# A change to a kernel

A Trainium2 kernel in raw Bass for eight cores. Each change is traced through the code before it is run; then its result is given, and at the end why.

## The inputs

From the reference program:

~~~python
kernel_name = 'mk_xattn_ffn_d1_seqx_r2_94c7ef'
~~~

The reference program's inputs, by name, type and shape, before any split over the cores:

~~~text
x: float32 [16, 224, 512]
ctx_1024: float32 [16, 750, 512]
mask_BxS2_ik0: int32 [16, 750]
L0_xattn_Wq: float32 [512, 512]
L0_xattn_bq: float32 [512]
L0_xattn_Wk: float32 [512, 512]
L0_xattn_bk: float32 [512]
L0_xattn_Wv: float32 [512, 512]
L0_xattn_bv: float32 [512]
L0_xattn_Wo: float32 [512, 512]
L0_xattn_bo: float32 [512]
L0_ffn_w_gate: float32 [2048, 512]
L0_ffn_w_up: float32 [2048, 512]
L0_ffn_w_down: float32 [512, 2048]
~~~

## The kernel

This version passes the check below. Parts that the changes do not touch are left out, as marked.

~~~python
from contextlib import ExitStack, contextmanager
import concourse.bass as bass
from concourse import mybir
ALU = mybir.AluOpType
ACT = mybir.ActivationFunctionType
AX = mybir.AxisListType
F32 = mybir.dt.float32
F32R = mybir.dt.float32r
# ... lines 9 to 14 stand in the diff
B = BATCH // CORES
NH, HD = 16, 32
INNER = 2048
KC, IC = H // P, INNER // P
TOK = B * SQ
QT = SQ // 2
TILES = TOK // QT
WIN = 192
CH = WIN // 2
KEYS = B * WIN
STARTS = [SK - WIN, SK - 2 * WIN, SK - 3 * WIN, 0]
OVERLAP = 4 * WIN - SK
NWIN = len(STARTS)
UH = NH // 2
UNITS = B * NH // UH
PAIRS = UH // 2
VC = HD + 1
VP = 3 * VC
ROWS = 3 * HD
AUG = ROWS + 3
FULL = 256
QPAD, KPAD = FULL - SQ, FULL - WIN
QW = UH * SQ + QPAD
SCALE = HD ** -0.5
MASKED = -(2.0 ** 100)
MAGIC = 12582912.0
EPS = 1e-5
NBLK = INNER // 512
FREE = INNER * H // P
CHUNKS = 4
CF = FREE // CHUNKS
PRODUCTS = ((0, 0), (0, 1), (1, 0))
FFN_WEIGHTS = ("gate", "up", "down")
HALF = INNER // 2
LATE_ROOM = 2 * (2 * KC * (H + TOK) + 2 * QW) + 4 * NH * VP
LATE = IC * H + 2 * INNER + 2 * 2 * 512 + 2 * INNER + IC * QT + 2 * 2 * H + 2 * 2 * 2 * KC * QT
EARLY_ROOM = 2 * 2 * QW
EARLY = 2 * 2 * 2 * KC * QT + 2 * H + 2 * H + 2 * KC * QT
def at_least(eng, sem, value):
    if value > 0:
        eng.wait_ge(sem, value)
@contextmanager
def phase_semaphores(nc, tag):
    with ExitStack() as ctx:
        yield lambda name: ctx.enter_context(nc.semaphore(tag + name))
@contextmanager
def cleared_semaphores(nc, tag):
    taken = []
    def sem(name):
        taken.append(nc.alloc_semaphore(name=tag + name))
        return taken[-1]
    yield sem
    nc.all_engine_barrier()
    nc.clear_and_free_semaphores(taken)
    nc.all_engine_barrier()
class Ternary:
    def __init__(self, nc, c, d, ctx):
        sem = lambda n: ctx.enter_context(nc.semaphore("t_" + n))
# ... lines 73 to 79 stand in the diff
            sp.wait_ge(self.done[k], m)
        rows = self.d[FFN_WEIGHTS[m]].rearrange("(a p) n -> p a n", p=P)
        a = rows.shape[1] // CHUNKS
        sp.dma_start(self.c["raw"][:, k * CF:(k + 1) * CF].rearrange("p (a n) -> p a n", a=a),
                     rows[:, k * a:(k + 1) * a]).then_inc(self.loaded[k], 16)
    def magnitude(self, act, m, k, junk):
        at_least(act, self.summed, CHUNKS * m + k)
        act.wait_ge(self.loaded[k], 16 * (m + 1))
        self.nc.scalar.activation(junk, self.c["raw"][:, k * CF:(k + 1) * CF], ACT.Abs,
                                  accum_out=self.c["part"][:, m, k:k + 1]).then_inc(self.summed, 1)
    def total(self, pe, m, out):
        pe.wait_ge(self.summed, CHUNKS * (m + 1))
        self.nc.tensor.matmul(out, self.c["ones"][:], self.c["part"][:, m, :], start=True, stop=True,
                              skip_group_check=True).then_inc(self.totalled, 1)
    def mean(self, dve, m, tot):
        c, nc = self.c, self.nc
        dve.wait_ge(self.totalled, m + 1)
        nc.vector.tensor_reduce(c["wsum"][:, m:m + 1], tot, AX.X, ALU.add).then_inc(self.mean_chain, 1)
        dve.wait_ge(self.mean_chain, 2 * m + 1)
        nc.vector.tensor_scalar(c["wmean"][:, m:m + 1], c["wsum"][:, m:m + 1], 1.0 / (INNER * H), 1e-5,
                                ALU.mult, ALU.max).then_inc(self.mean_chain, 1)
        dve.wait_ge(self.mean_chain, 2 * m + 2)
        nc.vector.reciprocal(c["winv"][:, m:m + 1], c["wmean"][:, m:m + 1]).then_inc(self.inverted, 1)
    def scale(self, eng, ops, m, k):
# ... lines 104 to 120 stand in the diff
                                  bias=self.c["unmagic"][:]).then_inc(self.done[k], 1)
    def ready(self, pe, m):
        for k in range(CHUNKS):
            pe.wait_ge(self.done[k], m + 1)
    def chunk(self, m, k):
        return self.flat(m)[:, k * CF:(k + 1) * CF]
    def flat(self, m):
        return self.c[FFN_WEIGHTS[m]][:].rearrange("p a n -> p (a n)")
class Split:
    def __init__(self, nc, sem, name, raw, parts):
        self.nc, self.raw, self.parts = nc, raw, parts
        self.loaded, self.hi, self.lo = sem(name + "_loaded"), sem(name + "_hi"), sem(name + "_lo")
    def load(self, sp, src):
        sp.dma_start(self.raw, src.rearrange("(c p) n -> p c n", p=P)).then_inc(self.loaded, 16)
    def high(self, act):
        act.wait_ge(self.loaded, 16)
        self.nc.scalar.activation(self.parts[:, 0], self.raw, ACT.Copy).then_inc(self.hi, 1)
    def low(self, eng, ops, k=slice(None)):
        eng.wait_ge(self.hi, 1)
        ops.tensor_tensor(self.parts[:, 1, k], self.raw[:, k], self.parts[:, 0, k].bitcast(F32), ALU.subtract).then_inc(self.lo, 1)
class KeysValues:
    def __init__(self, nc, c, d, sem, room, tag, w, out, pK, pV, general=False):
        sb = lambda n, s, t: room.enter_context(nc.sbuf_tensor(tag + n, s, t))
        self.nc, self.c, self.d, self.w, self.out, self.pK, self.pV = nc, c, d, w, out, pK, pV
        flat = lambda t: t.rearrange("p (c n) -> p c n", c=KC)
        self.general = general
        if general:
            self.ctx = sb("ctx", [P, 2, KC, KEYS], F32R)
            self.wk = self.wv = c["wo"]
            raw = c["up"][:].rearrange("p c n -> p (c n)").bitcast(F32)
            raw_k = raw_v = flat(raw[:, 0:KC * H])
            raw_ctx = flat(raw[:, KC * H:KC * (H + KEYS)])
            staged = [t[0:CH].rearrange("k a t -> k (a t)")[:, 0:H].bitcast(F32) for t in out]
        else:
            self.wk, self.wv = sb("wk", [P, 2, KC, H], F32R)[:], sb("wv", [P, 2, KC, H], F32R)[:]
            self.ctx = sb("ctx", [P, 2, KC, KEYS], F32R)
            raw_k, raw_v = (flat(c["raw"][:, k * CF:(k + 1) * CF]) for k in (1, 2))
# ... lines 158 to 200 left out
    def high_keys(self, act, m, stored=None, before=0):
# ... lines 202 to 204 left out
        self.nc.scalar.activation(self.out[m][:, 0, 0:KEYS], self.pK[m][:, 0:KEYS], ACT.Identity,
                                  bias=self.c["bias"][:, KC + m:KC + m + 1]).then_inc(self.k_hi, 1)
    def low_keys(self, dve, m):
        dve.wait_ge(self.k_hi, m + 1)
        self.nc.vector.scalar_tensor_tensor(out=self.out[m][:, 1, 0:KEYS], in0=self.pK[m][:, 0:KEYS],
                                            scalar=self.c["bias"][:, KC + m:KC + m + 1],
                                            in1=self.out[m][:, 0, 0:KEYS].bitcast(F32),
                                            op0=ALU.add, op1=ALU.subtract).then_inc(self.k_lo, 1)
# ... lines 213 to 218 left out
        for sem, value in others:
# ... lines 220 to 228 left out
    def masked_values(self, act, j):
# ... lines 230 to 233 left out
        self.nc.scalar.activation(self.v32[j % 2], self.pV[j % 2][0:CH, :], ACT.Copy,
                                  scale=self.c["mask_col"][:, self.w, j % 2, j // 2:j // 2 + 1]).then_inc(self.v_taken, 1)
# ... lines 236 to 242 left out
    def middle_part(self, act, j):
        act.wait_ge(self.v_rest, j + 1)
        self.nc.scalar.activation(self.part(j, 1), self.heads(self.v1f[j % 2]), ACT.Copy).then_inc(self.v_mid, 1)
# ... lines 246 to 271 left out
class Projection:
    def __init__(self, nc, c, d, ctx, tern, room, spare):
        sb = lambda n, s, t: room.enter_context(nc.sbuf_tensor("j_" + n, s, t))
        sem = lambda n: ctx.enter_context(nc.semaphore("j_" + n))
        self.nc, self.c, self.d, self.tern = nc, c, d, tern
# ... lines 277 to 290 left out
        chunk = lambda k: c["raw"][:, k * CF:(k + 1) * CF].rearrange("p (c n) -> p c n", c=KC)
# ... lines 292 to 316 left out
    def next_loads(self, sp):
# ... lines 318 to 321 left out
        sp.dma_start(self.c["bias"][:], d["bias"]).then_inc(self.small_loaded, 16)
# ... lines 323 to 370 left out
    def pool_constants(self, pool):
# ... lines 372 to 378 left out
        nc.gpsimd.memset(c["unmagic"][:], -MAGIC).then_inc(self.ident_ready, 1)
# ... lines 380 to 415 left out
    def dve_start(self, dve):
# ... lines 417 to 425 left out
        nc.vector.tensor_scalar(self.veps[:], self.mv[:, :, 1], EPS, None, ALU.add).then_inc(self.veps_ready, 1)
# ... lines 427 to 429 left out
        for j in range(TILES):
            nc.vector.tensor_scalar(self.xt(j), self.xt(j), self.mv[:, j, 0:1], self.rstd[:, j:j + 1],
                                    ALU.subtract, ALU.mult).then_inc(self.normed, 1)
# ... lines 433 to 438 left out
    def low_queries(self, dve, m):
        dve.wait_ge(self.q_hi, m + 1)
        self.nc.vector.scalar_tensor_tensor(out=self.out[m][:, 1, :], in0=self.pQ[m][:, 0:TOK], scalar=self.c["bias"][:, m:m + 1],
                                            in1=self.out[m][:, 0, :].bitcast(F32), op0=ALU.add, op1=ALU.subtract).then_inc(self.q_lo, 1)
    def masks(self, dve):
# ... lines 444 to 453 left out
        nc.vector.tensor_scalar(self.mbias, self.mask_w, -MASKED, MASKED, ALU.mult, ALU.add).then_inc(self.mask_chain, 1)
# ... lines 455 to 471 left out
    def parts_of_bv(self, dve):
        dve.wait_ge(self.bv_hi, 1)
        self.nc.vector.scalar_tensor_tensor(out=self.c["minus_bv"][:], in0=self.bv_high[:].bitcast(F32), scalar=self.c["ident"][0:2, 1:2],
                                            in1=self.bv_rows, op0=ALU.mult, op1=ALU.subtract).then_inc(self.bv_lo, 1)
# ... lines 476 to 479 left out
    def act_start(self, act):
        nc, c = self.nc, self.c
        self.s_wq.high(act)
        for j in range(TILES):
            act.wait_ge(self.turned, j + 1)
            nc.scalar.activation(c["xT"][:, 0, :, j * QT:(j + 1) * QT], self.turned_x(j), ACT.Copy).then_inc(self.hi_ready, 1)
# ... lines 486 to 488 left out
    def high_queries(self, act, m):
        act.wait_ge(self.q_ready, m + 1)
        self.nc.scalar.activation(self.out[m][:, 0, :], self.pQ[m][:, 0:TOK], ACT.Identity,
                                  bias=self.c["bias"][:, m:m + 1]).then_inc(self.q_hi, 1)
    def act_rest(self, act):
        nc, kv, tern = self.nc, self.kv, self.tern
# ... lines 495 to 500 left out
        nc.scalar.activation(self.bv_high[:], self.bv_rows, ACT.Copy).then_inc(self.bv_hi, 1)
# ... lines 502 to 544 left out
        pe.wait_ge(self.mask_col_done, 1)
        pe.wait_ge(self.bv_lo, 1)
        for j in range(4):
            kv.pe_values(pe, j)
def flag_phase(nc, p):
    with nc.Block() as block:
        @block.sync
        def _(sp):
            p.first_loads(sp)
        @block.gpsimd
        def _(pool):
            p.pool_constants(pool)
        @block.vector
        def _(dve):
            p.dve_flag(dve)
        @block.scalar
        def _(act):
            p.act_count(act)
def projection_phase(nc, p):
    tern = p.tern
    with nc.Block() as block:
        @block.sync
        def _(sp):
            p.next_loads(sp)
            p.rest_loads(sp)
            p.last_loads(sp)
            for k in range(CHUNKS):
                tern.load(sp, 1, k)
            for t in p.q_loaded:
                sp.wait_ge(t, 16 * 3)
            for t in p.kv.k_loaded:
                sp.wait_ge(t, 16 * 4)
        @block.gpsimd
        def _(pool):
            p.pool_start(pool)
            p.pool_rest(pool)
            for k in range(CHUNKS):
                tern.scale(pool, nc.gpsimd, 0, k)
        @block.vector
        def _(dve):
            p.dve_start(dve)
            p.dve_rest(dve)
            tern.mean(dve, 0, p.pM[:, 0:CHUNKS])
        @block.scalar
        def _(act):
            p.act_start(act)
            p.act_rest(act)
            for k in range(CHUNKS):
                tern.signs(act, 0, k)
        @block.tensor
        def _(pe):
            p.pe_start(pe)
            p.pe_rest(pe)
            tern.total(pe, 0, p.pM[:, 0:CHUNKS])
def place(n):
    return n % 2, n // 2
class Ffn:
    CA, CB = 7, 8
    def __init__(self, nc, c, d, tern, ctx, tile):
        sem = lambda n: ctx.enter_context(nc.semaphore("m_" + n))
        self.nc, self.c, self.d, self.tern, self.att = nc, c, d, tern, None
        tile("down", [P, IC, H], BF16)
        self.h = tile("h", [QT, INNER], F32)
        self.sl = [tile(f"sl{i}", [QT, 512], F32) for i in range(2)]
        self.hq = [tile(f"hq{i}", [QT, INNER], BF16) for i in range(2)]
        self.hqT = tile("hqT", [P, IC, QT], BF16)
        self.y = [tile(f"y{i}", [QT, H], F32) for i in range(2)]
        self.oT = [None, None] + [tile(f"oT{t}", [P, 2, KC, QT], F32R) for t in (2, 3)]
        tile("rest_of_late_room", [P, LATE_ROOM - LATE], BF16)
        self.oT[0:2] = [tile(f"oT{t}", [P, 2, KC, QT], F32R) for t in (0, 1)]
        self.xn = tile("xn", [QT, H], F32)
        self.xq = [tile(f"xq{i}", [QT, H], BF16) for i in range(2)]
        self.xqT = [tile(f"xqT{i}", [P, KC, QT], BF16) for i in range(2)]
        tile("rest_of_early_room", [P, EARLY_ROOM - EARLY], BF16)
        self.x1_all = tile("x1", [QT, TILES * H], F32)
        self.x1 = [self.x1_all[:, t * H:(t + 1) * H] for t in range(TILES)]
        self.unused = tile("unused", [QT, 1], F32)
        self.stats, self.mv = tile("stats", [QT, 6], F32), tile("mv", [QT, 2], F32)
        self.veps, self.rstd = tile("veps", [QT, 1], F32), tile("rstd", [QT, 1], F32)
        self.amax, self.clip, self.qs = tile("amax", [QT, 1], F32), tile("clip", [QT, 1], F32), tile("qs", [QT, 2], F32)
        self.gu, self.dq = ([tile(f"{n}{t}", [QT, k], F32) for t in range(TILES)] for n, k in (("gu", 2), ("dq", 1)))
        self.hmax, self.hclip, self.hs = tile("hmax", [QT, NBLK + 1], F32), tile("hclip", [QT, 1], F32), tile("hs", [QT, 2], F32)
        bank = c["bank"]
        self.pT, self.pX, self.pG, self.pU, self.pD = bank[0], bank[1], bank[2:4], bank[4:6], bank[7]
        self.pH, self.pH0, self.pH1 = (bank[i].bitcast(BF16).rearrange("p (k t) -> p k t", t=P) for i in (6, 0, 1))
# ... lines 630 to 658 left out
    def biased(self, pool, t):
        pool.wait_ge(self.bo_loaded, 16)
        pool.wait_ge(self.x_loaded[t], 16)
        self.nc.gpsimd.tensor_tensor(self.x1[t], self.x1[t], self.c["bo"][0:QT, :], ALU.add).then_inc(self.x_biased, 1)
# ... lines 663 to 745 left out
    def high_o(self, act, t):
        act.wait_ge(self.o_turned, t + 1)
        self.nc.scalar.activation(self.oT[t][:, 0], self.turned_o, ACT.Copy).then_inc(self.o_hi, 1)
    def place_x(self, act, t):
        act.wait_ge(self.xq_turned, t + 1)
        at_least(act, self.gu_ready, NBLK * (t - 1))
        self.nc.scalar.activation(self.xqT[t % 2][:], self.turned_x, ACT.Copy).then_inc(self.xq_placed, 1)
    def silu(self, act, t, n):
        act.wait_ge(self.gu_ready, NBLK * t + n + 1)
        at_least(act, self.h_ready, NBLK * t + n - 1)
        self.nc.scalar.activation(self.sl[n % 2][:], self.pG[n % 2][0:QT, :], ACT.Silu, scale=self.gu[t][:, 0:1]).then_inc(self.sl_ready, 1)
    def place_h(self, act, t, g):
# ... lines 758 to 760 left out
        self.nc.scalar.activation(self.hqT[:, 8 * g:8 * g + 8, :], self.hidden_bank(t, g)[:, :, 0:QT], ACT.Copy).then_inc(self.h_placed, 1)
    def place_first(self, act):
        act.wait_ge(self.h_turned, 2 * TILES - 1)
        act.wait_ge(self.d_ready, TILES - 1)
        self.nc.scalar.activation(self.hqT[:, 0:4, :], self.pH[:, 0:4, 0:QT], ACT.Copy).then_inc(self.h_placed, 1)
# ... lines 766 to 769 left out
    def scale_h(self, act, t, g):
        act.wait_ge(self.chain_b, self.CB * t + self.CB)
        half = self.h[:, g * HALF:(g + 1) * HALF]
        self.nc.scalar.activation(half, half, ACT.Copy, scale=self.hs[:, 1:2], bias=MAGIC).then_inc(self.h_scaled[g], 1)
# ... lines 774 to 776 left out
    def residual(self, dve, t):
        dve.wait_ge(self.a_ready, t + 1)
        dve.wait_ge(self.x_biased, t + 1)
        self.nc.vector.tensor_tensor(self.x1[t], self.pX[0:QT, :], self.x1[t], ALU.add).then_inc(self.x1_ready, 1)
    def moments(self, dve, t):
# ... lines 782 to 786 left out
        self.nc.vector.tensor_scalar(self.veps[:], self.mv[:, 1:2], EPS, None, ALU.add).then_inc(self.veps_ready, 1)
    def scaled(self, dve, t):
        dve.wait_ge(self.rstd_ready, t + 1)
        self.nc.vector.tensor_scalar(self.xn[:], self.x1[t], self.mv[:, 0:1], self.rstd[:], ALU.subtract, ALU.mult).then_inc(self.chain_a, 1)
        dve.wait_ge(self.chain_a, self.CA * t + 2)
        self.nc.vector.tensor_reduce(self.amax[:], self.xn[:], AX.X, ALU.max, apply_absolute_value=True).then_inc(self.chain_a, 1)
    def quantised(self, dve, t):
        dve.wait_ge(self.tern.mean_chain, 4)
        dve.wait_ge(self.chain_a, self.CA * t + 3)
        self.nc.vector.tensor_scalar(self.clip[:], self.amax[:], 1e-5, None, ALU.max).then_inc(self.chain_a, 1)
        dve.wait_ge(self.chain_a, self.CA * t + 4)
        self.nc.vector.reciprocal(self.qs[:, 0:1], self.clip[:]).then_inc(self.chain_a, 1)
        self.nc.vector.tensor_scalar(self.gu[t][:], self.c["wmean"][0:QT, 0:2], self.clip[:], 1.0 / 127.0, ALU.mult, ALU.mult).then_inc(self.chain_a, 1)
        dve.wait_ge(self.chain_a, self.CA * t + 6)
        self.nc.vector.tensor_scalar(self.qs[:, 1:2], self.qs[:, 0:1], 127.0, None, ALU.mult).then_inc(self.chain_a, 1)
        dve.wait_ge(self.chain_a, self.CA * t + 7)
        self.nc.vector.tensor_scalar(self.xn[:], self.xn[:], self.qs[:, 1:2], MAGIC, ALU.mult, ALU.add).then_inc(self.xq_scaled, 1)
        dve.wait_ge(self.xq_scaled, t + 1)
        at_least(dve, self.xq_turned, t - 1)
        self.nc.vector.tensor_scalar(self.xq[t % 2][:], self.xn[:], -MAGIC, 127.0, ALU.add, ALU.min).then_inc(self.xq_ready, 1)
    def gated(self, dve, t, n):
# ... lines 808 to 810 left out
        self.nc.vector.tensor_tensor(self.h[:, n * 512:(n + 1) * 512], self.sl[n % 2][:], self.pU[n % 2][0:QT, :], ALU.mult).then_inc(self.h_ready, 1)
# ... lines 812 to 815 left out
    def hidden_scale(self, dve, t):
        done = self.CB * t + NBLK
        dve.wait_ge(self.tern.mean_chain, 6)
        dve.wait_ge(self.chain_b, done)
        self.nc.vector.tensor_reduce(self.hmax[:, NBLK:NBLK + 1], self.hmax[:, 0:NBLK], AX.X, ALU.max).then_inc(self.chain_b, 1)
        dve.wait_ge(self.chain_b, done + 1)
        self.nc.vector.tensor_scalar(self.hclip[:], self.hmax[:, NBLK:NBLK + 1], self.gu[t][:, 1:2], 1e-5, ALU.mult, ALU.max).then_inc(self.chain_b, 1)
        dve.wait_ge(self.chain_b, done + 2)
        self.nc.vector.reciprocal(self.hs[:, 0:1], self.hclip[:]).then_inc(self.chain_b, 1)
        self.nc.vector.tensor_scalar(self.dq[t][:], self.hclip[:], self.c["wmean"][0:QT, 2:3], 1.0 / 127.0, ALU.mult, ALU.mult).then_inc(self.dq_ready, 1)
        dve.wait_ge(self.chain_b, done + 3)
        self.nc.vector.tensor_scalar(self.hs[:, 1:2], self.hs[:, 0:1], self.gu[t][:, 1:2], 127.0, ALU.mult, ALU.mult).then_inc(self.chain_b, 1)
    def quantised_h(self, dve, t, g):
# ... lines 829 to 831 left out
        self.nc.vector.tensor_scalar(self.hq[t % 2][:, at], self.h[:, at], -MAGIC, 127.0, ALU.add, ALU.min).then_inc(self.hq_ready, 1)
    def result(self, dve, t):
# ... lines 834 to 836 left out
        self.nc.vector.scalar_tensor_tensor(out=self.y[t % 2][:], in0=self.pD[0:QT, :], scalar=self.dq[t][:], in1=self.x1[t],
                                       op0=ALU.mult, op1=ALU.add).then_inc(self.y_ready, 1)
    def result_last(self, dve, g):
# ... lines 840 to 845 left out
        self.nc.vector.scalar_tensor_tensor(out=self.y[t % 2][:, at], in0=out[0:QT, 0:H // 2], scalar=self.dq[t][:], in1=self.x1[t][:, at],
                                            op0=ALU.mult, op1=ALU.add).then_inc(self.y_ready, 1)
# ... lines 848 to 857 left out
    def scale_last(self, pool):
        pool.wait_ge(self.chain_b, self.CB * TILES)
        half = self.h[:, HALF:]
        self.nc.gpsimd.tensor_scalar(half, half, self.hs[:, 1:2], MAGIC, ALU.mult, ALU.add).then_inc(self.h_scaled[1], 1)
    def pool_main(self, pool):
        for k in range(CHUNKS):
            self.tern.scale(pool, self.nc.gpsimd, 2, k)
# ... lines 865 to 868 left out
    def pe_early(self, pe, i, p):
        if i == 5:
            (self.turn_o, self.project)[p % 2](pe, p // 2)
        if (i, p) == (6, 1):
            pe.wait_ge(self.x1_ready, 2)
            self.tern.total(pe, 2, self.pX[:, 0:CHUNKS])
# ... lines 875 to 907 left out
    def act_main(self, act):
        tern = self.tern
# ... lines 910 to 912 left out
        tern.signs(act, 2, 0)
        self.silu(act, 0, 2)
        self.place_x(act, 1)
        tern.signs(act, 2, 1)
        self.silu(act, 0, 3)
        tern.signs(act, 2, 2)
        self.scale_h(act, 0, 0)
        for t in range(1, TILES):
# ... lines 921 to 926 left out
            if t == 1:
                tern.signs(act, 2, 3)
# ... lines 929 to 937 left out
    def dve_early(self, dve, i, p):
# ... lines 939 to 944 left out
        if (i, p) == (5, 3):
            self.scaled(dve, 0)
# ... lines 947 to 949 left out
        if (i, p) == (6, 1):
            self.moments(dve, 1)
            self.tern.mean(dve, 2, self.pX[:, 0:CHUNKS])
        if (i, p) == (6, 3):
            self.scaled(dve, 1)
    def dve_main(self, dve):
        for t in range(TILES):
            self.gated(dve, t, 0)
            if t == 0:
                self.quantised(dve, 1)
            else:
                self.quantised_h(dve, t - 1, 1)
            self.gated(dve, t, 1)
            if t < 2:
                self.low_o(dve, t + 2)
            self.largest(dve, t, 0)
            self.largest(dve, t, 1)
            if t in (1, 2):
                self.quantised(dve, t + 1)
            if t > 1:
                self.result(dve, t - 2)
            self.gated(dve, t, 2)
            self.largest(dve, t, 2)
            if t < 2:
                self.residual(dve, t + 2)
                self.moments(dve, t + 2)
            self.gated(dve, t, 3)
            self.largest(dve, t, 3)
            self.hidden_scale(dve, t)
            if t < 2:
                self.scaled(dve, t + 2)
            if t == TILES - 1:
                self.result(dve, t - 1)
            self.quantised_h(dve, t, 0)
        self.quantised_h(dve, TILES - 1, 1)
        self.place_second(dve)
        for g in range(2):
            self.result_last(dve, g)
FAST, MAXIMA, WEIGHTS = range(3)
LOADED = {1: ((1, 0), (1, 1), (1, 2), (1, 3)), 3: ((2, 0), (2, 1), (2, 2), (2, 3))}
# ... lines 990 to 1000 stand in the diff
    tern = proj.tern if fast else None
    with ExitStack() as ctx:
        sb = lambda n, s, t: ctx.enter_context(nc.sbuf_tensor(tag + n, s, t))
        sem = ctx.enter_context(phase_semaphores(nc, tag) if fast else cleared_semaphores(nc, tag))
        mx = [sb(f"mx{i}", [QT, 2, UH], F32) for i in range(UNITS)]
        pS = c["bank"][0:2]
        sums = pS[0][:, 504:504 + CHUNKS]
        nm = [sb(f"nm{i}", [UH, 2, SQ], F32R) for i in range(2)]
        p32 = [sb(f"p32_{i}", [CH, 2, 2 * SQ], F32) for i in range(HELD32)]
        phi = [sb(f"phi{i}", [CH, 2, 2 * SQ], FP16) for i in range(HELD)]
        plo = [sb(f"plo{i}", [CH, 2, 2 * SQ], FP16) for i in range(HELD)]
        junk = sb("junk", [P, CF], BF16) if fast else None
        ou = [sb(f"ou{i}", [QT, 2 * UH, VC], F32) for i in range(2)]
        rs = [sb(f"rs{i}", [QT, 2 * UH], F32) for i in range(2)]
        pE = [c["banks"][0:CH, 2 * i + 2:2 * i + 4, :] for i in range(2)]
        pO = [c["bank"][6 + i][0:QT, 0:4 * VP].rearrange("q (g x) -> q g x", x=VP) for i in range(2)]
        s_ready, max_done, chain = sem("s_ready"), sem("max_done"), sem("chain")
        rows_turned, row_high, rows_split = sem("rows_turned"), sem("row_high"), sem("rows_split")
        rows_loaded = [sem(f"rows_loaded{n}") for n in range(UNITS)]
        e_ready, p_ready, hi_ready, lo_ready = sem("e_ready"), sem("p_ready"), sem("hi_ready"), sem("lo_ready")
        o_ready, o_taken, inverted, normed, acc_kept = sem("o_ready"), sem("o_taken"), sem("inverted"), sem("normed"), sem("acc_kept")
        if fast:
            ffn.att = {"rows_split": rows_split, "normed": normed, "p_ready": p_ready, "o_taken": o_taken}
        block = ctx.enter_context(nc.Block())
        def score_banks(n):
            return pS + c["bank"][6:8] if fast and n < 2 else pS
        def row_of(n, q):
            return score_banks(n)[q + (2 if fast and n == 0 else 0)][0:UH, 2 * WIN:2 * WIN + QT]
        def schedule(step):
            if fast:
                for i in range(UNITS + 3):
                    step(i, *(i - k if 0 <= i - k < UNITS else None for k in range(4)))
# ... lines 1033 to 1035 left out
        @block.sync
        def _(sp):
            def rows_in(n):
                g, b = place(n)
                sp.wait_ge(rows_split, 2 * n + 2)
                for part in range(2):
                    sp.dma_start(c["qh"][b][ROWS + 1 + part:ROWS + 2 + part, g, 0:UH * SQ].rearrange("r (h t) -> r h t", t=SQ).bitcast(F32),
                                 nm[n % 2][:, part, :].bitcast(F32)).then_inc(rows_loaded[n], 16)
            if fast:
                proj.next_loads(sp)
                proj.rest_loads(sp)
            if weights:
                for n in range(UNITS):
                    rows_in(n)
                    if fast and n == 0:
                        proj.last_loads(sp)
                        sp.wait_ge(proj.mask_chain, 4)
                        sp.wait_ge(proj.bv_lo, 1)
                        ffn.load(sp)
                    if fast:
                        for m, k in LOADED.get(n, ()):
                            tern.load(sp, m, k)
                for n in range(UNITS):
                    sp.wait_ge(rows_loaded[n], 32)
            if fast:
                ffn.store(sp)
        @block.gpsimd
        def _(pool):
            def low_parts(n, p):
                k = PAIRS * n + p
                pool.wait_ge(hi_ready, k + 1)
                at_least(pool, o_ready, k - HELD + 1)
                nc.gpsimd.tensor_tensor(plo[k % HELD][:], p32[k % HELD32][:], phi[k % HELD][:], ALU.subtract).then_inc(lo_ready, 1)
            def step(i, now, last, before, old):
# ... lines 1070 to 1077 stand in the diff
                proj.pool_start(pool)
                proj.pool_rest(pool)
            if weights:
                schedule(step)
            if fast:
                ffn.pool_main(pool)
        @block.scalar
        def _(act):
            def exponentials(n, p):
                k = PAIRS * n + p
                act.wait_ge(e_ready, k + 1)
                at_least(act, lo_ready, k - HELD32 + 1)
                nc.scalar.activation(p32[k % HELD32][:], pE[k % 2][:, :, 0:2 * SQ], ACT.Exp, scale=SCALE).then_inc(p_ready, 1)
                act.wait_ge(p_ready, k + 1)
                at_least(act, o_ready, k - HELD + 1)
                nc.scalar.activation(phi[k % HELD][:], p32[k % HELD32][:], ACT.Copy).then_inc(hi_ready, 1)
            def step(i, now, last, before, old):
                for p in range(PAIRS):
# ... lines 1096 to 1103 stand in the diff
                        ffn.act_early(act, i, p)
            if fast:
                proj.act_start(act)
                proj.act_rest(act)
                act.wait_ge(tern.summed, CHUNKS)
                act.wait_ge(proj.kv.v_split, 4)
            if weights:
                schedule(step)
            if fast:
                ffn.act_main(act)
        @block.tensor
        def _(pe):
            def scores(n, h, last):
                g, b = place(n)
                out = score_banks(n)
                if fast and h == 0:
                    proj.operands_ready(pe, n)
                if fast and n == 0 and h == 2:
                    pe.wait_ge(proj.kv.v_taken, 4)
                at_least(pe, max_done, UH * n + h - len(out) + 1)
                if fast and n == 1 and h in (2, 3):
                    pe.wait_ge(rows_split, h - 1)
                if fast and n > 1 and h in (4, 5):
                    pe.wait_ge(rows_split, 2 * (n - 1) + h - 3)
                for q in range(2):
                    at = h * KEYS + b * WIN
                    ins = nc.tensor.matmul(out[h % len(out)][0:QT, q * WIN:q * WIN + FULL],
                                           c["qh"][b][0:ROWS + 1, g, h * SQ + q * QT:h * SQ + (q + 1) * QT],
                                           c["kh"][g][0:ROWS + 1, at:at + FULL], start=True, stop=True, skip_group_check=True)
                if last is not None:
                    pe.wait_ge(max_done, UH * n + h % 2 + 1)
                    ins = rows(last, h % 2)
                ins.then_inc(s_ready, 1)
# ... lines 1137 to 1208 left out
        @block.vector
        def _(dve):
# ... lines 1211 to 1234 left out
            def take(n, p):
                dve.wait_ge(o_ready, PAIRS * n + p + 1)
                nc.vector.tensor_reduce(ou[n % 2][:, 4 * p:4 * p + 4, :], pO[p % 2][:].rearrange("q g (t x) -> q g x t", t=3),
                                        AX.X, ALU.add).then_inc(o_taken, 1)
            def scaled(n, total, factor_of):
                g, b = place(n)
                for q in range(2):
                    grouped = total.rearrange("q (h a) x -> q a h x", a=2)[:, q, :, 1:VC]
                    factor = factor_of.rearrange("q (h a) -> q a h", a=2)[:, q, :].rearrange("q (h o) -> q h o", o=1)
                    ins = nc.vector.tensor_tensor(c["o"][:, 2 * b + q, g * UH * HD:(g + 1) * UH * HD].rearrange("q (h x) -> q h x", x=HD),
                                                  grouped, factor.to_broadcast([QT, UH, HD]), ALU.mult)
                ins.then_inc(normed, 1)
            def normalise(n):
                dve.wait_ge(o_taken, PAIRS * n + PAIRS)
                nc.vector.reciprocal(rs[n % 2][:], ou[n % 2][:, :, 0]).then_inc(inverted, 1)
                dve.wait_ge(inverted, n + 1)
                scaled(n, ou[n % 2][:], rs[n % 2][:])
            def accumulate(n):
# ... lines 1253 to 1255 left out
                    nc.vector.tensor_copy(kept, now).then_inc(acc_kept, 1)
                else:
                    nc.vector.tensor_tensor(kept, kept, now, ALU.add).then_inc(acc_kept, 1)
                dve.wait_ge(acc_kept, n + 1)
                if w == NWIN - 1:
                    total = acc["o"][:, n, :].rearrange("q (g x) -> q g x", x=VC)
                    nc.vector.reciprocal(rs[n % 2][:], total[:, :, 0]).then_inc(inverted, 1)
                    dve.wait_ge(inverted, n + 1)
                    scaled(n, total, rs[n % 2][:])
            def fetch(n):
                nc.vector.tensor_copy(mx[n][:].rearrange("q a h -> q (a h)"), acc["mx"][:, n, :]).then_inc(max_done, UH)
            def step(i, now, last, before, old):
                if not fast and weights:
                    fetch(before)
                    split_rows(before, 0, False)
                    split_rows(before, 1, False)
                if fast and last == 0:
                    split_rows(last, 0, False)
                    split_rows(last, 1, False)
                for p in range(PAIRS):
                    if fast and (i, p) == UP_TOTALLED:
                        tern.mean(dve, 1, sums)
                    for q in range(2):
                        if now is not None:
                            if fast and q == 0 and (i, p) in TOTALLED:
                                dve.wait_ge(s_ready, UH * now + 2 * p + 1)
                                tern.mean(dve, TOTALLED[(i, p)], sums)
                            reduce(now, 2 * p + q)
                        if last and p == 1:
                            split_rows(last, q, now is None)
                    if old is not None and p < 3:
                        take(old, p + 1)
                    if old is not None and p == 2:
# ... lines 1289 to 1299 stand in the diff
                    keep(now)
                if before is not None and not fast:
                    for p in range(1, PAIRS):
                        take(before, p)
                    accumulate(before)
            if fast:
                proj.dve_start(dve)
                proj.dve_rest(dve)
            schedule(step)
            if fast:
                ffn.dve_main(dve)
def restore_wo_phase(nc, c, d, tag):
    with ExitStack() as ctx:
        raw = c["up"][:].rearrange("p c n -> p (c n)").bitcast(F32)[:, 0:KC * H].rearrange("p (c n) -> p c n", c=KC)
        sem = ctx.enter_context(cleared_semaphores(nc, tag))
        s_wo = Split(nc, sem, "s_wo", raw, c["wo"])
        block = ctx.enter_context(nc.Block())
        @block.sync
        def _(sp):
            s_wo.load(sp, d["wo"])
        @block.scalar
        def _(act):
            s_wo.high(act)
        @block.vector
        def _(dve):
            s_wo.low(dve, nc.vector)
def ternary_phase(nc, c, d, tern, tag):
    with ExitStack() as ctx:
        tot = c["bank"][0][:, 0:CHUNKS]
        junk = ctx.enter_context(nc.sbuf_tensor(tag + "junk", [P, CF], BF16))
        block = ctx.enter_context(nc.Block())
        @block.sync
        def _(sp):
            for k in range(CHUNKS):
                tern.load(sp, 2, k)
        @block.scalar
        def _(act):
            for k in range(CHUNKS):
                tern.magnitude(act, 1, k, junk[:])
# ... lines 1339 to 1353 stand in the diff
        sem = ctx.enter_context(cleared_semaphores(nc, tag))
        out = [sb(f"out{i}", [P, 2, KEYS], F32R) for i in range(KC)]
        kv = KeysValues(nc, c, d, sem, ctx, tag, w, out, c["bank"][2:6], c["bank"][6:8], general=True)
        block = ctx.enter_context(nc.Block())
        @block.sync
        def _(sp):
            kv.load_keys(sp)
            kv.load_values(sp)
            for m in range(KC):
                kv.store_keys(sp, m)
            for g in range(2):
                kv.gather_keys(sp, g, ())
            for g in range(2):
                sp.wait_ge(kv.k_loaded[g], 16 * 4)
        @block.scalar
        def _(act):
            kv.s_wk.high(act)
            kv.s_ctx.high(act)
            kv.high_wv(act)
            for m in range(KC):
                kv.high_keys(act, m)
            kv.act_values(act)
        @block.vector
        def _(dve):
            kv.s_wk.low(dve, nc.vector)
            kv.s_ctx.low(dve, nc.vector)
            for m in range(KC):
                kv.low_keys(dve, m)
            kv.dve_values(dve)
        @block.gpsimd
        def _(pool):
            kv.s_wv.low(pool, nc.gpsimd)
            kv.mark(pool)
            kv.pool_values(pool)
        @block.tensor
        def _(pe):
            for m in range(KC):
                kv.pe_keys(pe, m, kv.k_lo, 0)
            for j in range(4):
                kv.pe_values(pe, j)
def general_attention(nc, c, d, tern):
    with ExitStack() as ctx:
        acc = {"mx": ctx.enter_context(nc.sbuf_tensor("acc_mx", [QT, UNITS, 2 * UH], F32)),
               "o": ctx.enter_context(nc.sbuf_tensor("acc_o", [QT, UNITS, 2 * UH * VC], F32))}
        for mode, tag in ((MAXIMA, "gm"), (WEIGHTS, "gw")):
            for w in range(NWIN):
                if w or mode == WEIGHTS:
                    window_phase(nc, c, d, f"{tag}k{w}_", w)
                attention_phase(nc, c, d, f"{tag}{w}_", mode, acc=acc, w=w)
    restore_wo_phase(nc, c, d, "go_")
    ternary_phase(nc, c, d, tern, "g_")
def ffn_phase(nc, f):
    steps = [(i, p) for i in (4, 5, 6) for p in range(PAIRS)]
    with nc.sbuf_tensor("gf_junk", [P, CF], BF16) as junk, nc.Block() as block:
        @block.sync
        def _(sp):
            f.load(sp)
            f.store(sp)
        @block.gpsimd
        def _(pool):
            for i, p in steps:
                f.pool_early(pool, i, p)
            f.pool_main(pool)
        @block.tensor
        def _(pe):
            for i, p in steps:
                f.pe_early(pe, i, p)
            f.pe_main(pe)
        @block.scalar
        def _(act):
            for k in range(CHUNKS):
                f.tern.magnitude(act, 2, k, junk[:])
            for i, p in steps:
                f.act_early(act, i, p)
            f.act_main(act)
        @block.vector
        def _(dve):
            for i, p in steps:
                f.dve_early(dve, i, p)
            f.dve_main(dve)
def build(nc, d):
    c = {}
    with ExitStack() as ctx:
# ... lines 1437 to 1443 left out
        keep("bias", [P, 2 * KC], F32)
# ... lines 1445 to 1449 left out
        for name in ("wsum", "wmean", "winv"):
            keep(name, [P, 3], F32)
        keep("part", [P, 3, CHUNKS], F32)
        keep("wo", [P, 2, KC, H], F32R)
        keep("raw", [P, FREE], F32)
        c["banks"] = ctx.enter_context(nc.psum_tensor("banks", [P, 8, 512], F32))
        c["bank"] = [c["banks"][:, i, :] for i in range(8)]
        tern = Ternary(nc, c, d, ctx)
# ... lines 1458 to 1487 left out
def kernel(**inputs):
# ... lines 1489 to 1494 left out
    shared["bias"] = np.ascontiguousarray(np.concatenate([a["b" + n].reshape(KC, P).T for n in "qk"], axis=1))
# ... lines 1496 to 1512 left out
~~~

## The check

Each version is built for the chip and then run in the instruction-level simulator with its race detector on. The run must end, and the outputs must be finite and agree with the reference within bounds. A version can fail by a data race, a semaphore race, a deadlock, NaN or inf, wrong values, a read of memory that it has not written, or a refusal by the build. The simulator fills memory that was never written with NaN and refuses most reads of bytes that still belong to an earlier tile. The race detector takes semaphore waits and drains, with what follows from them, as order. Queue order serves between TensorE's matmuls and transposes, except in the row-tile case below; on another engine it does not order a compute instruction's write after an earlier compute instruction's read, whatever the distance. It also counts as data races, when nothing orders them, two engines on one PSUM bank and 32-partition quadrant, reads included; two matmuls from different row tiles of one tiling mode into one bank and quadrant; and two Pool instructions in which different Q7 cores both read or both write the same 16 partitions, the cores being counted from each operand's start partition. A wait on an engine's compute instruction covers its earlier compute instructions. Most reads of SBUF or PSUM bytes last written under another tensor's name are refused, padding included.

## Change 1, to the kernel above

~~~diff
--- before.py
+++ after.py
@@ -9,6 +9,7 @@
 BF16 = mybir.dt.bfloat16
 FP16 = mybir.dt.float16
 I32 = mybir.dt.int32
+I16 = mybir.dt.int16
 CORES = 8
 P = 128
 BATCH, SQ, SK, H = 16, 224, 750, 512
@@ -73,7 +74,7 @@
         self.nc, self.c, self.d = nc, c, d
         self.loaded = [sem(f"loaded{i}") for i in range(CHUNKS)]
         self.summed, self.totalled, self.mean_chain = sem("summed"), sem("totalled"), sem("mean_chain")
-        self.inverted, self.clipped = sem("inverted"), sem("clipped")
+        self.inverted, self.rounded = sem("inverted"), sem("rounded")
         self.scaled, self.done = ([sem(f"{n}{k}") for k in range(CHUNKS)] for n in ("scaled", "done"))
     def load(self, sp, m, k):
         if m:
@@ -104,17 +105,13 @@
         eng.wait_ge(self.inverted, m + 1)
         r = self.c["raw"][:, k * CF:(k + 1) * CF]
         ops.tensor_scalar(r, r, self.c["winv"][:, m:m + 1], MAGIC, ALU.mult, ALU.add).then_inc(self.scaled[k], 1)
-    def scale_act(self, act, m, k):
-        act.wait_ge(self.inverted, m + 1)
-        r = self.c["raw"][:, k * CF:(k + 1) * CF]
-        self.nc.scalar.activation(r, r, ACT.Copy, scale=self.c["winv"][:, m:m + 1], bias=MAGIC).then_inc(self.scaled[k], 1)
-    def clip(self, dve, m, k, nth):
+    def ternary(self, dve, m, k, nth):
         t = self.chunk(m, k)
-        dve.wait_ge(self.scaled[k], m + 1)
-        self.nc.vector.tensor_scalar(t, self.c["raw"][:, k * CF:(k + 1) * CF], MAGIC + 1.0, -MAGIC,
-                                     ALU.min, ALU.add).then_inc(self.clipped, 1)
-        dve.wait_ge(self.clipped, nth)
-        self.nc.vector.tensor_scalar(t, t, -1.0, None, ALU.max).then_inc(self.done[k], 1)
+        dve.wait_ge(self.inverted, m + 1)
+        self.nc.vector.tensor_scalar(t.bitcast(I16), self.c["raw"][:, k * CF:(k + 1) * CF], self.c["winv"][:, m:m + 1], 1.0,
+                                     ALU.mult, ALU.min).then_inc(self.rounded, 1)
+        dve.wait_ge(self.rounded, nth)
+        self.nc.vector.tensor_scalar(t, t.bitcast(I16), -1.0, None, ALU.max).then_inc(self.done[k], 1)
     def signs(self, act, m, k):
         act.wait_ge(self.scaled[k], m + 1)
         self.nc.scalar.activation(self.chunk(m, k), self.c["raw"][:, k * CF:(k + 1) * CF], ACT.Sign,
@@ -990,11 +987,8 @@
 SUMMED = {(2, 3): (1, 0), (3, 0): (1, 1), (3, 1): (1, 2), (3, 2): (1, 3), (4, 3): (2, 0), (5, 1): (2, 1), (5, 3): (2, 2), (6, 0): (2, 3)}
 TOTALLED = {(2, 0): 0}
 UP_TOTALLED = (4, 0)
-SCALED = {(1, 3): (0, 0), (2, 0): (0, 1)}
-SCALED_ACT = {(2, 1): (0, 2), (2, 2): (0, 3), (3, 3): (1, 1), (4, 0): (1, 3)}
-SCALED_DVE = {(4, 0): (1, 0), (4, 2): (1, 2)}
-CLIPPED = {(2, 1): (0, 0), (2, 2): (0, 1), (2, 3): (0, 2), (3, 0): (0, 3),
-           (4, 0): (1, 0), (4, 1): (1, 1), (4, 2): (1, 2), (4, 3): (1, 3)}
+TERNARY = {(1, 3): (0, 0), (2, 0): (0, 1), (2, 1): (0, 2), (2, 2): (0, 3),
+           (3, 3): (1, 0), (4, 0): (1, 1), (4, 1): (1, 2), (4, 2): (1, 3)}
 def attention_phase(nc, c, d, tag, mode, proj=None, ffn=None, acc=None, w=0):
     fast, maxima, weights = mode == FAST, mode in (FAST, MAXIMA), mode in (FAST, WEIGHTS)
     HELD32, HELD = 2, 4 if fast else 3
@@ -1070,8 +1064,6 @@
                 for p in range(PAIRS):
                     if before is not None:
                         low_parts(before, p)
-                    if fast and (i, p) in SCALED:
-                        tern.scale(pool, nc.gpsimd, *SCALED[(i, p)])
                     if fast:
                         ffn.pool_early(pool, i, p)
             if fast:
@@ -1096,8 +1088,6 @@
                     if before is not None:
                         exponentials(before, p)
                     if fast:
-                        if (i, p) in SCALED_ACT:
-                            tern.scale_act(act, *SCALED_ACT[(i, p)])
                         if (i, p) in SUMMED:
                             tern.magnitude(act, *SUMMED[(i, p)], junk[:])
                     if fast:
@@ -1289,11 +1279,9 @@
                         normalise(old)
                     if before is not None and p == 3:
                         take(before, 0)
-                    if fast and (i, p) in SCALED_DVE:
-                        tern.scale(dve, nc.vector, *SCALED_DVE[(i, p)])
-                    if fast and (i, p) in CLIPPED:
-                        m, k = CLIPPED[(i, p)]
-                        tern.clip(dve, m, k, CHUNKS * m + k + 1)
+                    if fast and (i, p) in TERNARY:
+                        m, k = TERNARY[(i, p)]
+                        tern.ternary(dve, m, k, CHUNKS * m + k + 1)
                     if fast:
                         ffn.dve_early(dve, i, p)
                 if now is not None and not fast:
@@ -1339,15 +1327,11 @@
         @block.tensor
         def _(pe):
             tern.total(pe, 1, tot)
-        @block.gpsimd
-        def _(pool):
-            for k in range(CHUNKS):
-                tern.scale(pool, nc.gpsimd, 1, k)
         @block.vector
         def _(dve):
             tern.mean(dve, 1, tot)
             for k in range(CHUNKS):
-                tern.clip(dve, 1, k, k + 1)
+                tern.ternary(dve, 1, k, k + 1)
 def window_phase(nc, c, d, tag, w):
     with ExitStack() as ctx:
         sb = lambda n, s, t: ctx.enter_context(nc.sbuf_tensor(tag + n, s, t))
~~~

### Trace

1. The hunks in order.
- Hunk 1 adds the dtype name `I16`.
- Hunk 2 replaces the semaphore `clipped` with `rounded`; `scaled[k]`, `done[k]` and `inverted` stay.
- Hunk 3 removes `scale_act` and `clip` and adds `ternary`: two Vector instructions on `chunk(m, k)` (bf16, seen as int16) and `raw` chunk k. `scale` and `signs` stay.
- Hunk 4 removes `SCALED`, `SCALED_ACT`, `SCALED_DVE` and `CLIPPED` and adds `TERNARY`, with first slot (1, 3). `TOTALLED` and `UP_TOTALLED` are unchanged.
- Hunk 5 drops the Pool scalings in the attention step.
- Hunk 6 drops the Scalar scalings.
- Hunk 7 drops the Vector scalings and clips and calls `tern.ternary(dve, m, k, CHUNKS * m + k + 1)`.
- Hunk 8 drops the Pool block of `ternary_phase` and calls `tern.ternary(dve, 1, k, k + 1)`.

2. Are the operands of the new instructions legal? The first reads `raw` (fp32, SBUF), takes the `[P, 1]` fp32 scalar `winv[:, m:m + 1]` and the immediate 1.0, and writes `t.bitcast(I16)`. bf16 and int16 are both two bytes, so the shape [P, CF] holds, and the tensor keeps its name. The second reads those bytes as int16 and writes `t` as bf16 in place, element for element. The Trainium skill says Vector arithmetic is fp32 inside and that streams are converted. Each instruction has one tensor input, so the rule on two SBUF inputs in different quadrants does not arise. Nothing printed makes the build refuse these forms.

3. Are the values right? The multiply by `winv` and the `min` with 1.0 come before the conversion to int16. The outcome needs that conversion to round to nearest, which the Trainium skill does not say. The `max` with -1.0 afterwards gives -1, 0 or 1, exact in bf16. The question stays open and matters only if the run ends.

4. Is `rounded` counted properly? In the fast path `nth` is 4m + k + 1. The order in `TERNARY` is (0,0), (0,1), (0,2), (0,3), (1,0), ..., (1,3), so `nth` runs 1, 2, ..., 8, one increment each. In `ternary_phase` m is 1 and `nth` is k + 1, so 1 to 4, and in `projection_phase` `signs` handles m = 0 without touching `rounded`. The counts close, and `dve.wait_ge(self.rounded, nth)` orders the second instruction after the first.

5. Is the read of `raw` ordered against its neighbours? The wait `dve.wait_ge(self.inverted, m + 1)` follows `mean`, which follows `totalled`, which follows `summed` at 4(m + 1), and each `magnitude` waits `self.loaded[k]` at 16(m + 1). The data is therefore in place. The next load of chunk k waits `self.done[k]`, raised by the second instruction, after the wait on `rounded` has shown the first to be complete. No race appears here.

6. Who raises `inverted`, and when? Only `mean` does, by `.then_inc(self.inverted, 1)`, on the Vector engine. In the fast path `mean` for m = 0 is issued by
`if fast and q == 0 and (i, p) in TOTALLED: ... tern.mean(dve, TOTALLED[(i, p)], sums)`
with `TOTALLED = {(2, 0): 0}`. The new `TERNARY` holds `(1, 3): (0, 0)`. Does the Vector stream reach the wait before its own producer?

Run `schedule`. At i = 0, no entry of `TERNARY` matches. At i = 1, p = 0, 1 and 2 match nothing. At p = 3, `tern.ternary(dve, 0, 0, 1)` issues `dve.wait_ge(self.inverted, 1)`. At that point `inverted` is 0, because `mean` for m = 0 stands at i = 2, p = 0, later in the same stream.

Could an earlier call exist in the left-out part of `dve_rest`? `projection_phase` calls `p.dve_rest(dve)` and then, separately, `tern.mean(dve, 0, p.pM[:, 0:CHUNKS])`, so `dve_rest` does not supply that mean. The wait cannot be met: the engine waits for an instruction behind it in its own queue. In the old version `SCALED` put this wait at (1, 3) on Pool, where waiting for Vector was harmless.

7. Would the later entries fare better? `(3, 3): (1, 0)` waits `inverted` at 2, but `UP_TOTALLED = (4, 0)` issues `mean` for m = 1 afterwards on the same stream. That is a second self-wait of the same kind, hidden behind the first. The entries (2, 0) to (2, 2) and (4, 0) to (4, 2) follow their means within the slot order, so they close.

8. What lost its producer with the removed blocks? `signs` still has `act.wait_ge(self.scaled[k], m + 1)`. For m = 2, called in `act_main` as `tern.signs(act, 2, 0)`, it needs 3. Before, chunk 0 had three increments on the fast path: (0, 0) on Pool by `SCALED`, (1, 0) on Vector by `SCALED_DVE`, and m = 2 by `pool_main`. Chunk 1 had (0, 1) on Pool, (1, 1) on Scalar, and m = 2; chunks 2 and 3 likewise had three. `ternary` raises `rounded` and `done[k]`, never `scaled[k]`. After the change the printed increments are only the one from `self.tern.scale(pool, self.nc.gpsimd, 2, k)`, so `scaled[k]` reaches 1 and the wait for 3 never passes. This is a second, independent deadlock on the fast path.

9. Does the general path escape? `projection_phase` scales m = 0 on Pool, giving `scaled[k]` = 1, and `signs(act, 0, k)` waits for 1, which is met. In `ternary_phase`, `tern.mean(dve, 1, tot)` precedes the `ternary` calls, so `inverted` reaches 2 in time; `done[k]` rises to 2 and the load of m = 2 can proceed. The removed Pool block no longer raises `scaled[k]`. `ffn_phase` then runs `pool_main`, giving 2, while `tern.signs(act, 2, 0)` waits for 3. That path hangs as well, so the branch taken at run time does not change the kind of failure.

10. Could another failure come first? Before slot (1, 3) the Vector stream of the fast path is unchanged, and so are the loads and projections. On Scalar and Pool only instructions were removed. The first fault met on the fast path is therefore the Vector self-wait on `inverted`, certain on every schedule because the producer is later in the same in-order stream. The short `scaled[k]` count ranks second and is certain on both paths. The rounding question of step 3 is never reached. The forecast is that the run will not end: a deadlock, first at `dve.wait_ge(self.inverted, m + 1)` in slot (1, 3), or at `signs` for m = 2 if the general path is taken.

Verdict before the run: it deadlocks (chance of passing: 2 in 100).

### Result

The version deadlocked.

~~~text
DeadlockException: Deadlock detected!
simulate(): machine quiescent with 13 timeline(s) still parked — deadlock:
  Core 0: DVE waits for an instruction of its own.
  The program has branches, so an instruction said to be still to come may never run.
  Core 0: DVE is stuck at I-1938 (TensorScalarPtr, kernel.py:111): t_inverted (Sem107) is 0 and must be >= 1. DVE I-1947 (Reciprocal, kernel.py:103) would add 1, but comes 5 instructions after this wait, on the same engine; 5 more instructions would add to it.
  Core 0: PL is stuck at I-272 (TensorTensor, kernel.py:1062): f_hi_ready (Sem226) is 2 and must be >= 3. ACT I-435 (Activation, kernel.py:1085) would add 1, but comes 2 instructions after I-432, where ACT is stuck; 13 more instructions would add to it.
  Core 0: ACT is stuck at I-432 (EventSemaphore, just before kernel.py:1082): f_e_ready (Sem224) is 2 and must be >= 3. PE I-933 (Ma
~~~

## Trying a fix

Steps 6 and 7 found the self-wait: DVE at I-1938 needs t_inverted 1, holds 0, and I-1947 comes later. Step 8 found the short `scaled[k]`. Repair needs slots behind both means, and `ternary` counting on `scaled[k]`, which serves both paths. The message is cut at PE.

~~~diff
--- before.py
+++ after.py
@@ -75,5 +75,5 @@
         self.loaded = [sem(f"loaded{i}") for i in range(CHUNKS)]
         self.summed, self.totalled, self.mean_chain = sem("summed"), sem("totalled"), sem("mean_chain")
-        self.inverted, self.rounded = sem("inverted"), sem("rounded")
+        self.inverted = sem("inverted")
         self.scaled, self.done = ([sem(f"{n}{k}") for k in range(CHUNKS)] for n in ("scaled", "done"))
     def load(self, sp, m, k):
@@ -110,6 +110,6 @@
         dve.wait_ge(self.inverted, m + 1)
         self.nc.vector.tensor_scalar(t.bitcast(I16), self.c["raw"][:, k * CF:(k + 1) * CF], self.c["winv"][:, m:m + 1], 1.0,
-                                     ALU.mult, ALU.min).then_inc(self.rounded, 1)
-        dve.wait_ge(self.rounded, nth)
+                                     ALU.mult, ALU.min).then_inc(self.scaled[k], 1)
+        dve.wait_ge(self.scaled[k], m + 1)
         self.nc.vector.tensor_scalar(t, t.bitcast(I16), -1.0, None, ALU.max).then_inc(self.done[k], 1)
     def signs(self, act, m, k):
@@ -988,6 +988,6 @@
 TOTALLED = {(2, 0): 0}
 UP_TOTALLED = (4, 0)
-TERNARY = {(1, 3): (0, 0), (2, 0): (0, 1), (2, 1): (0, 2), (2, 2): (0, 3),
-           (3, 3): (1, 0), (4, 0): (1, 1), (4, 1): (1, 2), (4, 2): (1, 3)}
+TERNARY = {(2, 1): (0, 0), (2, 2): (0, 1), (2, 3): (0, 2), (3, 0): (0, 3),
+           (4, 0): (1, 0), (4, 1): (1, 1), (4, 2): (1, 2), (4, 3): (1, 3)}
 def attention_phase(nc, c, d, tag, mode, proj=None, ffn=None, acc=None, w=0):
     fast, maxima, weights = mode == FAST, mode in (FAST, MAXIMA), mode in (FAST, WEIGHTS)
~~~

Both means now precede their waits on the Vector engine, and `done[k]` rises in the slots that `CLIPPED` used. Each `scaled[k]` reaches 1, 2 and 3 on either path, and Pool's third increment follows the third mean, so no wait is miscounted. What the deadlock hid remains: the conversion to int16 must round to nearest, and a left-out line could depend on the former Pool or Scalar scalings. Neither seems likely to fail. Chance of passing: 84 in 100.

The patched version passed the check.

The run confirms that the patched version ends with values within bounds; it was not run on a chip. The patch cures both faults: the waits follow their means, and `scaled[k]` gets its three increments. It gives up some of the change's early slots: (2, 0) already follows its mean, yet the first entry stands at (2, 1). `nth` is left unused in `ternary`. No run tested a hunk alone or shows the general path.

## Why change 1 failed

The Trainium skill describes the VectorE queue as strict FIFO, so a wait placed ahead of its only producer on that engine can never be met. Before the change the wait at (1, 3) sat on Pool, leaving Vector free to run `mean`, and the removed scalings kept `scaled[k]` in step with `signs`. A chip would hang too: the skill names unsatisfiable semaphore waits as a cause of hangs.

The trace in hindsight. Step 6 decided it, by running the slots in order and using the separate `tern.mean` call to rule out a left-out producer. Steps 7 to 9 hold as well, but the failing run stopped before the faults of steps 7 and 8, and it was not on the general path of step 9. Step 3 left the int16 rounding open. The patched version keeps the arithmetic of both instructions and changes only the semaphore between them, so the pass shows that the simulator accepts their values; the chip's rounding stays open.

To carry over. When work that waits on a semaphore moves from another engine to the engine that raises it, check that each wait comes after its producer in that engine's program order. One slot may hold both if the code issues the producer first, as (4, 0) does in the patched version. Where the removed work also raised a counter, recount the waits that remain on it.
